# A change to a kernel

A Trainium2 kernel in raw Bass. Each change is traced through the code before it is run; then its result is given, and at the end why.

## The inputs

From the reference program:

~~~python
kernel_name = 'mk_vit_tower_cls_d1_tok_img256_84b0ac'
~~~

The reference program's inputs, by name, type and shape:

~~~text
x: float32 [16, 512, 512, 1]
cls_tok: float32 [1, 1, 256]
L0_tok_pos_emb: float32 [4096, 64]
L0_tok_dense_w: float32 [256, 256]
L0_tok_dense_b: float32 [256]
L0_attn_W_Q: float32 [256, 256]
L0_attn_W_K: float32 [256, 256]
L0_attn_W_V: float32 [256, 256]
L0_ffn_router_w: float32 [8, 256]
L0_ffn_w1: float32 [8, 256, 256]
L0_ffn_b1: float32 [8, 256]
L0_ffn_w2: float32 [8, 256, 256]
L0_ffn_b2: float32 [8, 256]
~~~

## The kernel

This version passes the check below. Parts that the changes do not touch are left out, as marked.

~~~python
from contextlib import ExitStack
import numpy as np
import concourse.bass as bass
from concourse import mybir
F32 = mybir.dt.float32
F32R = mybir.dt.float32r
U32 = mybir.dt.uint32
I32 = mybir.dt.int32
BF16 = mybir.dt.bfloat16
ALU = mybir.AluOpType
ACT = mybir.ActivationFunctionType
AX = mybir.AxisListType
P = 128
IMG, PATCH = 512, 16
B = 16
D = 256
KC = D // P
S = (IMG // PATCH) ** 2
TILES = 4
W = TILES * P
NJ = S // W
NB = B * NJ
E = 8
GAMMA = 0.96875
DECAY = GAMMA ** P
EPS = 1e-5
TOKENS = B * (S + 1)
DX = D + E
QKV = 2 * KC * D + KC * DX
REC = D + 16
AT_SHARE, AT_ROW = D, D + E
REGION = TOKENS + W
DUMMY = E
NX = (2 * TOKENS + E * (W - 1)) // W
STEPS = 4
NX = -(-NX // STEPS) * STEPS
MIN_X = -(-2 * TOKENS // W)
MOST = -(-TOKENS // W)
SCATTERS = 16 * 2 * TILES
ADDS = 16 * TILES
PADS = 16 * (NX - MIN_X + 2 + -(-(NX - MIN_X) // 2) + E)
def vit_kernel(nc, x_fm, pos_fm, dense_w, dense_b, bias_cols, cls_rows, wq, wk, wv, router_fm, w1, b1_fm, w2, b2,
               rope, mask, ident, iota, before, rows, cls_row, pad_row, starts, steps, numbers, adds_before, odd_rows, out):
    assert NX - MOST > 0
    records = nc.dram_tensor("records", [E * REGION + NX * W, REC], F32, kind="Internal").ap()
    top = ExitStack()
    with top:
        def sem(name):
            return top.enter_context(nc.semaphore(name))
        def wait(eng, s, value):
            if not isinstance(value, int) or value > 0:
                eng.wait_ge(s, value)
        def sb(name, shape, dt=F32):
            return top.enter_context(nc.sbuf_tensor(name, shape, dt))
        pair = [top.enter_context(nc.psum_tensor(f"pair{n}", [P, 2, 512], F32)) for n in range(4)]
        raw = sb("raw", [P, E, 2, KC, D])
        expert_of = sb("expert_of", [P, NX], I32)
        record_of = sb("record_of", [P, NX], I32)
        adds_due = sb("adds_due", [P, NX], I32)
        pad = sb("pad", [P, TILES, REC])
        ident_sb = sb("ident_sb", [P, P])
        scattered = [sem(f"scattered{j}") for j in range(NJ)]
        cls_scattered, pads_stored = sem("cls_scattered"), sem("pads_stored")
        arrivals = [(s, SCATTERS * B) for s in scattered] + [(cls_scattered, 32), (pads_stored, PADS)]
        phase1(nc, sem, wait, pair, raw, expert_of, record_of, pad, ident_sb, scattered, cls_scattered, pads_stored,
               records, x_fm, pos_fm, dense_w, dense_b, bias_cols, cls_rows,
               wq, wk, wv, router_fm, w1, w2, rope, mask, ident, iota, before, rows, cls_row, pad_row, starts, steps,
               numbers, adds_before, odd_rows, adds_due, out)
        phase2(nc, sem, wait, pair, raw, expert_of, record_of, adds_due, ident_sb, arrivals, records, b1_fm, b2, out)
def phase1(nc, sem, wait, pair, raw, expert_of, record_of, pad, ident_sb, scattered, cls_scattered, pads_stored,
           records, x_fm, pos_fm, dense_w, dense_b, bias_cols, cls_rows,
# ... lines 72 to 74 left out
    with ctx:
        def sb(name, shape, dt=F32):
            return ctx.enter_context(nc.sbuf_tensor(name, shape, dt))
# ... lines 78 to 127 left out
        def query_key(buf):
            return buf[:, 0:2 * KC * D].rearrange("p (m k n) -> p m k n", m=2, k=KC)
        def value(buf):
            return buf[:, 2 * KC * D:QKV].rearrange("p (k n) -> p k n", k=KC)
# ... lines 132 to 153 left out
        fuller = sb("fuller", [P, E, MOST])
        blocks_of = sb("blocks_of", [P, E])
        blocks_to = sb("blocks_to", [P, E])
        ones = sb("ones", [P, E])
        past, past_blocks = (buf[:, 0, :, :].rearrange("p a n -> p (a n)")[:, 0:NX * E]
                             .rearrange("p (x e) -> p x e", e=E) for buf in (by_cos, by_sin))
        short, early = (buf[:, 1, :, :].rearrange("p a n -> p (a n)")[:, 0:NB * E]
                        .rearrange("p (x e) -> p x e", e=E) for buf in (by_cos, by_sin))
        expert_f = sb("expert_f", [P, NX])
        skipped = sb("skipped", [P, NX])
        real_expert = sb("real_expert", [P, NX])
        stays = sb("stays", [P, NX])
        has_round = sb("has_round", [P, NX])
        adds_before_sb = sb("adds_before_sb", [P, NX])
        record_f = sb("record_f", [P, NX])
        end_of = sb("end_of", [P, E], I32)
        ends = sb("ends", [P, NB, E])
        odd_rows_sb = sb("odd_rows_sb", [P, TILES, REC - D], I32)
        full_at = sb("full_at", [P, E])
        last_at = sb("last_at", [P, E])
        first_block = sb("first_block", [P, E])
        last_block = sb("last_block", [P, E])
        clear = sb("clear", [P, E + 1])
        clear_step = sb("clear_step", [P, E])
        apart_x = sb("apart_x", [P, NX])
# ... lines 179 to 224 left out
        EARLY, LATE = 10 * 16, 12 * 16
        ROUTE = 9
        PLACE = 5
        def parity(j, d):
            return (j + d) % NJ
        def image(i, j, d):
            return i + (j + d) // NJ
        def lives(i, j, d):
            return not isinstance(i, int) or 0 <= NJ * i + j + d < NB
        def own(i, j, d=0):
            return NJ * i + j + d + 1
        def both(i, j, d=0):
            return own(i, j, d) + 1
        def states_through(i, j, d=0):
            last = NJ * TILES - 1
            return last * image(i, j, d) + (last if parity(j, d) == NJ - 1 else TILES * (parity(j, d) + 1))
        def state_tiles(j):
            return range(TILES - 1 if j == NJ - 1 else TILES)
        def wait_apart(eng, s, count):
            eng.wait_ge(s, count)
            eng.sem_inc(apart, 1)
        def first_turn(i, j):
            return isinstance(i, int) and i == j == 0
        def schedule(eng, turn):
            for i in range(2):
                for j in range(NJ):
                    turn(i, j)
            with eng.Fori(2, B - 1) as i:
                for j in range(NJ):
                    turn(i, j)
            for i in (B - 1, B):
                for j in range(NJ):
                    turn(i, j)
# ... lines 258 to 271 left out
            def load_x(i, j):
                wait(sp, x_hi_done, own(i, j, -1))
                wait(sp, x_lo_done, own(i, j, -1))
                sp.dma_start(x_sb[:, :, :], x_fm[bass.ds(NJ * i + j, 1)].rearrange("a p k t -> (a p) k t"))\
                    .then_inc(x_loaded, 16)
            def store_r(i, j):
                sp.wait_ge(r_done, both(i, j))
                sp.dma_start(out[bass.ds(i * (S + 1) + 1 + j * W, W)].rearrange("(c p) n -> p c n", p=P),
                             r_sb[:, j, :, :]).then_inc(r_stored[j], 16)
# ... lines 281 to 305 left out
            def turn(i, j):
                if lives(i, j, 2):
                    load_x(image(i, j, 2), j)
                if lives(i, j, -1):
                    store_r(image(i, j, -1), parity(j, -1))
# ... lines 311 to 322 left out
        def _(pe):
            def split_product(dst, x, w, x_stationary, low_ready=None):
                passes = [(k, 0, b) for k in range(KC) for b in (1, 0)] + [(k, 1, 0) for k in range(KC)]
                for n, (k, a, b) in enumerate(passes):
                    if a == 1 and k == 0 and low_ready:
                        low_ready()
                    lhs, rhs = (x[a](k), w[b](k)) if x_stationary else (w[b](k), x[a](k))
                    mm = pe.matmul(dst, lhs, rhs, start=(n == 0), stop=(n == len(passes) - 1))
                return mm
            def own_bank(buf_a, buf_b, c):
                return (buf_a if c < 2 else buf_b)[:, c % 2, 0:DX]
            def half_bank(buf, c, width=D):
                return buf[:, c // 2, (c % 2) * D:(c % 2) * D + width]
            def transpose_tiles(src, dst, ready, base, tiles, done):
                for k in range(KC):
                    for c in range(tiles):
                        if k == 0:
                            pe.wait_ge(ready, base + c + 1)
                        mm = pe.transpose(dst[:, k, c * P:(c + 1) * P], src[:, c, k * P:(k + 1) * P], ident_sb[:, :])
                    mm.then_inc(done, 1)
# ... lines 343 to 353 left out
            def transpose_a(i, j):
                wait(pe, h1_done, 2 * both(i, j, -2))
                pe.wait_ge(h0_done, 2 * own(i, j))
                for k in range(KC):
                    for c in range(TILES):
                        mm = pe.transpose(pair[3][:, k, c * P:(c + 1) * P], h0[:, j, c, k * P:(k + 1) * P],
                                          ident_sb[:, :])
                    mm.then_inc(at_mm, 1)
            def features(i, j, m):
                dst, done = ((pair[0], q_mm), (pair[1], k_mm))[m]
                x = (lambda k: a_hi[:, k, :]), (lambda k: a_lo[:, k, :])
                if m == 1:
                    wait(pe, z_done, states_through(i, j, -2) + 2 if lives(i, j, -1) else 0)
                    pe.wait_ge(a_hi_done, 2 * both(i, j))
                else:
# ... lines 369 to 372 left out
                for f in range(KC):
                    w = [lambda k, half=half: query_key(half)[:, m, k, f * P:(f + 1) * P]
                         for half in (qkv_hi, qkv_lo)]
                    low_ready = (lambda: pe.wait_ge(a_lo_done, 2 * both(i, j))) if m == 1 and f == 0 else None
                    split_product(dst[:, f, :], x, w, False, low_ready).then_inc(done, 1)
            def values(i, j):
                wait(pe, z_done, states_through(i, j, -1))
                for c in range(TILES):
                    x = [lambda k, half=half: half[:, k, c * P:(c + 1) * P] for half in (a_hi, a_lo)]
                    w = [lambda k, half=half: value(half)[:, k, :] for half in (qkv_hi, qkv_lo)]
                    mm = split_product(own_bank(pair[2], pair[3], c), x, w, True)
                    if c % 2:
                        mm.then_inc(v_mm, 1)
            def scores(i, j):
                pe.wait_ge(rope_done, 2 * own(i, j))
                wait(pe, h1_done, 2 * both(i, j, -1) if lives(i, j, -1) else 0)
                for c in range(TILES):
                    for k in range(KC):
# ... lines 391 to 402 left out
            def state_steps(i, j):
                for c in state_tiles(j):
                    if c == 1:
                        pe.wait_ge(p_done, own(i, j))
                        pe.wait_ge(placed, 1 if first_turn(i, j) else both(i, j, -2))
                    elif c == 3:
                        pe.wait_ge(z_done, states_through(i, j, -1) + 1)
# ... lines 410 to 430 left out
            def cls_logits():
                transpose_tiles(rec[:, 1, :, :], pair[0], normed, 0, 1, nt_mm)
                pe.wait_ge(nt_done, 2)
                for k in range(KC):
                    mm = pe.matmul(pair[0][:, 0, 0:E], nt_sb[:, k, :], router_sb[:, k, :], start=(k == 0),
                                   stop=(k == KC - 1))
                mm.then_inc(lg_mm, 1)
# ... lines 438 to 470 left out
            def router_columns(dst, turned):
                for k in range(KC):
                    for j in range(KC):
                        mm = pe.matmul(dst[:, k * E:(k + 1) * E], turned[:, j, k * P:(k + 1) * P], router_c[:, j, :],
                                       start=(j == 0), stop=(j == KC - 1))
                return mm
# ... lines 477 to 483 left out
            def position(part):
                for c in range(TILES):
                    at = (part * TILES + c) * P
                    for k in range(KC):
                        mm = pe.matmul(own_bank(pair[1], pair[2], c), pos_sb[:, k, at:at + P], dense_sb[:, k, :],
                                       start=(k == 0), stop=(k == KC - 1))
                mm.then_inc(posw_mm, 1)
# ... lines 491 to 528 left out
            def turn(i, j):
                if lives(i, j, 0):
                    features(i, j, 1)
                    values(i, j)
                if first_turn(i, j):
                    cls_logits()
                if lives(i, j, 0):
                    features(i, j, 0)
                if lives(i, j, -1):
                    retention(image(i, j, -1), parity(j, -1))
                if lives(i, j, 1):
                    project(image(i, j, 1), parity(j, 1))
                if first_turn(i, j):
                    pe.wait_ge(route, ROUTE)
                    pe.wait_ge(rope_mult, 1)
                    ranks(B)
                if lives(i, j, -2):
                    pe.wait_ge(route, ROUTE * both(i, j, -2))
                    pe.wait_ge(placed, both(i, j, -3))
                    if lives(i, j, -1):
                        pe.wait_ge(h1_done, 2 * both(i, j, -1))
                    else:
                        pe.wait_ge(z_done, (NJ * TILES - 1) * B)
                    ranks(P)
                if lives(i, j, 0):
                    scores(i, j)
                if lives(i, j, 1):
                    transpose_a(image(i, j, 1), parity(j, 1))
                if lives(i, j, 0):
                    state_steps(i, j)
# ... lines 559 to 561 left out
            def copy_banks(dst, src, need, count, done):
                for m in range(2):
                    act.wait_ge(need, count + m + 1)
                    act.activation(dst(m), src[:, m, :], ACT.Copy).then_inc(done, 1)
            def high_x(i, j):
                act.wait_ge(x_loaded, 16 * own(i, j))
                wait(act, h0_mm, 2 * own(i, j, -1))
                wait(act, x_lo_done, own(i, j, -1))
                act.activation(x_hi[:, :, :], x_sb[:, :, :], ACT.Copy).then_inc(x_hi_done, 1)
            def split_a(i, j):
                wait(act, q_mm, 2 * own(i, j, -1))
                copy_banks(lambda m: a_hi[:, m, :], pair[3], at_mm, 2 * both(i, j, -1), a_hi_done)
            def copy_v(i, j):
                wait(act, o_mm, 2 * own(i, j, -2))
                for m, buf in enumerate((pair[2], pair[3])):
                    act.wait_ge(v_mm, 2 * own(i, j, -1) + m + 1)
                    act.activation(v_sb[:, j, 2 * m:2 * m + 2, :], buf[:, :, 0:DX], ACT.Copy).then_inc(v_done, 1)
# ... lines 579 to 588 left out
            def second_norm(i, j):
                wait(act, scattered[j], SCATTERS * i)
                if isinstance(i, int) and i == j == 0:
                    act.wait_ge(cls_scattered, 32)
                act.wait_ge(shift_done, 2 * own(i, j))
                for c in range(TILES):
                    act.activation(rec[:, j, c, 0:D], h1[:, c, 0:D], ACT.Identity, bias=shift[:, c:c + 1],
                                   scale=rstd[1][:, c:c + 1]).then_inc(normed, 1)
            def residual(i, j):
                wait(act, r_stored[j], 16 * i)
                if isinstance(i, int) and i == j == 0:
                    act.wait_ge(cls_stored, 16)
                for c in range(TILES):
                    ins = act.activation(r_sb[:, j, c, :], h1[:, c, 0:D], ACT.Identity, bias=shift[:, c:c + 1],
                                         scale=keep[:, c:c + 1])
                ins.then_inc(r_done, 1)
            def exps(tiles, turn_no):
                act.wait_ge(below_done, turn_no + 1)
                act.activation(expo[:, 0:tiles, :], below[:, 0:tiles, :], ACT.Exp).then_inc(expo_done, 1)
# ... lines 608 to 634 left out
            def turn(i, j):
                if lives(i, j, 0):
                    copy_v(i, j)
                if first_turn(i, j):
                    exps(1, 0)
                if lives(i, j, -2):
                    exps(TILES, both(i, j, -3))
                if lives(i, j, 0):
                    copy_kt(i, j)
                if lives(i, j, 1):
                    split_a(image(i, j, 1), parity(j, 1))
                if lives(i, j, -1):
                    second_norm(image(i, j, -1), parity(j, -1))
                if lives(i, j, 2):
                    high_x(image(i, j, 2), j)
                if lives(i, j, -1):
                    residual(image(i, j, -1), parity(j, -1))
            schedule(act, turn)
        @block.vector
        def _(dve):
            def take_moments(which, src, tiles, turn_no):
                for c in range(tiles):
                    ins = dve.bn_stats(stats[which][:, c, :], src[:, c, 0:D])
                ins.then_inc(stats_done[which], 1)
                wait_apart(dve, stats_done[which], turn_no + 1)
                for c in range(tiles):
                    ins = dve.bn_aggr(moments[which][:, c, :], stats[which][:, c, :])
                ins.then_inc(moments_done[which], 1)
            def norm_cls(which, src, dst, scale, done):
                dve.wait_ge(moments_done[which], 1)
                dve.wait_ge(rstd_done[which], 1)
                dve.tensor_scalar(dst, src, moments[which][:, 0, 0:1], scale, ALU.subtract, ALU.mult).then_inc(done, 1)
            def add_position(i, j):
                wait(dve, h1_done, 2 * both(i, j, -2))
                for m, buf in enumerate((pair[0], pair[2])):
                    dve.wait_ge(h0_mm, 2 * own(i, j, -1) + m + 1)
                    at = j * TILES + 2 * m
                    dve.tensor_tensor(h0[:, j, 2 * m:2 * m + 2, :], buf[:, :, 0:DX], posw[:, at:at + 2, :], ALU.add)\
                        .then_inc(h0_done, 1)
            def first_moments(i, j):
                dve.wait_ge(h0_done, 2 * own(i, j))
                take_moments(0, h0[:, j, :, :], TILES, both(i, j, -1))
            def take_key_scale(i, j):
                dve.wait_ge(rstd_done[0], both(i, j))
                dve.tensor_tensor(key_scale[:, j, :], first_rstd[:, j, :], first_rstd[:, j, :], ALU.mult)\
                    .then_inc(scale_done, 1)
            def low_x(i, j):
                dve.wait_ge(x_hi_done, own(i, j))
                wait(dve, h0_mm, 2 * own(i, j, -1))
                dve.tensor_tensor(x_lo[:, :, :], x_sb[:, :, :], x_hi[:, :, :].bitcast(F32), ALU.subtract)\
                    .then_inc(x_lo_done, 1)
            def low_a(i, j):
                wait(dve, q_mm, 2 * own(i, j, -1))
                for m in range(2):
                    dve.wait_ge(a_hi_done, 2 * both(i, j, -1) + m + 1)
                    dve.tensor_tensor(a_lo[:, m, :], pair[3][:, m, :], a_hi[:, m, :].bitcast(F32), ALU.subtract)\
                        .then_inc(a_lo_done, 1)
            def rotate(i, j, m):
                src, mm, tables = ((pair[1], k_mm, 2), (pair[0], q_mm, 0))[m]
                wait(dve, rope_done, 2 * own(i, j, -1) - 1 + m)
                dve.wait_ge(mm, 2 * own(i, j))
                for dst, table in ((by_cos, tables), (by_sin, tables + 1)):
                    ins = dve.tensor_tensor(dst[:, m, :, :], src[:, :, :],
                                            rope_sb[:, table, j:j + 1, :].to_broadcast([P, 2, W]), ALU.mult)
                ins.then_inc(rope_mult, 1)
# ... lines 700 to 707 left out
            def states(i, j, tiles):
                for c in tiles:
# ... lines 710 to 713 left out
                    dve.scalar_tensor_tensor(z_sb[:, n + 1, :, :], z_sb[:, n, :, :], DECAY, pair[c % 3][:, :, 0:DX],
                                             ALU.mult, ALU.add).then_inc(z_done, 1)
            def after_retention(i, j):
                dve.wait_ge(r_done, both(i, j, -1))
# ... lines 718 to 725 left out
            def take_shift(i, j):
                dve.wait_ge(rstd_done[1], both(i, j))
                wait(dve, r_done, both(i, j, -1))
                dve.tensor_scalar(keep[:, :], rstd[1][:, :], 1.0, None, ALU.add).then_inc(shift_done, 1)
                dve.scalar_tensor_tensor(shift[:, :], moments[1][:, :, 0], -1.0, rstd[1][:, :], ALU.mult, ALU.mult)\
                    .then_inc(shift_done, 1)
            def take_logits(turn_no):
                dve.wait_ge(rstd_done[1], turn_no + 1)
                dve.tensor_tensor(lg[:, :, :], h1[:, :, D:DX], rstd[1][:, :].unsqueeze(2).to_broadcast([P, TILES, E]),
                                  ALU.mult).then_inc(lg_done, 1)
            def take_cls_logits():
                dve.wait_ge(lg_mm, 1)
                dve.tensor_copy(lg[:, 0, :], pair[0][:, 0, 0:E]).then_inc(cls_lg_done, 1)
                dve.wait_ge(cls_lg_done, 1)
                dve.tensor_copy(lg[:, 0, :], lg[:, 0, :]).then_inc(lg_done, 1)
            def router(tiles, turn_no, j):
                T = slice(0, tiles)
                shape = [P, tiles, E]
                landed = [ROUTE * turn_no]
                def step(ins):
                    ins.then_inc(route, 1)
                    landed[0] = landed[0] + 1
                def steps_landed():
                    dve.wait_ge(route, landed[0])
                wait_apart(dve, lg_done, turn_no + 1)
# ... lines 751 to 788 left out
            def keep_ends(i, j):
                dve.wait_ge(placed, both(i, j))
                dve.tensor_copy(ends[:, bass.ds(NJ * i + j, 1), :], free[:, :].unsqueeze(1))
# ... lines 792 to 800 left out
            def output_rows(i, j):
                dve.tensor_copy(rec[:, j, :, AT_ROW:AT_ROW + 1].bitcast(U32), rows_sb[:, j, :].unsqueeze(2))\
                    .then_inc(row_done, 1)
                dve.wait_ge(row_done, 2 * own(i, j, -1) + 1)
                dve.tensor_scalar(rows_sb[:, j, :], rows_sb[:, j, :], float(S + 1), None, ALU.add).then_inc(row_done, 1)
            dve.memset(mean_sb[:, :], 1.0 / D).then_inc(mean_set, 1)
            dve.memset(half[:, :], -0.5).then_inc(half_set, 1)
# ... lines 808 to 837 left out
            def add_bias(part):
                dve.wait_ge(posw_mm, part + 1)
                for m in range(2):
                    at = part * TILES + 2 * m
                    ins = dve.tensor_tensor(posw[:, at:at + 2, :], pair[1 + m][:, :, 0:DX],
                                            bias_sb[:, :].unsqueeze(1).to_broadcast([P, 2, DX]), ALU.add)
                ins.then_inc(posw_done, 1)
# ... lines 845 to 865 left out
            dve.wait_ge(cls_qkv, 3)
            dve.tensor_tensor(qk0, q0, k0, ALU.mult).then_inc(cls_score, 1)
            dve.wait_ge(cls_score, 1)
            dve.tensor_reduce(s0[:, :], qk0, AX.X, ALU.add).then_inc(cls_score, 1)
# ... lines 870 to 876 left out
            def turn(i, j):
                if lives(i, j, 1):
                    low_x(image(i, j, 1), parity(j, 1))
                if lives(i, j, 0):
                    rotate(i, j, 0)
                if lives(i, j, -2):
                    take_logits(both(i, j, -3))
                    wait(dve, scattered[j], SCATTERS * image(i, j, -2))
                    if isinstance(i, int) and i == 1 and j == 0:
                        dve.wait_ge(cls_scattered, 32)
                    router(TILES, both(i, j, -3), j)
                    output_rows(image(i, j, -2), j)
                if first_turn(i, j):
                    take_cls_logits()
                if lives(i, j, 0):
                    rotate(i, j, 1)
                    take_key_scale(i, j)
                if first_turn(i, j):
                    router(1, 0, 1)
                    take_ranks(0)
                    places(0, 1)
                if lives(i, j, -1):
                    after_retention(image(i, j, -1), parity(j, -1))
                if lives(i, j, 1):
                    add_position(image(i, j, 1), parity(j, 1))
                if lives(i, j, -2):
                    take_ranks(both(i, j, -3))
                    places(both(i, j, -3), j)
                if lives(i, j, 0):
                    masked(i, j)
                if lives(i, j, -1):
                    take_shift(image(i, j, -1), parity(j, -1))
                if lives(i, j, 0):
                    states(i, j, state_tiles(j)[:2])
                if lives(i, j, 1):
                    low_a(image(i, j, 1), parity(j, 1))
                if lives(i, j, 0):
                    states(i, j, state_tiles(j)[2:])
                if lives(i, j, -2):
                    keep_ends(image(i, j, -2), j)
                if lives(i, j, 1):
                    first_moments(image(i, j, 1), parity(j, 1))
            schedule(dve, turn)
            made = [0]
            def step(ins):
                ins.then_inc(table, 1)
                made[0] += 1
            def steps_landed():
                dve.wait_ge(table, made[0])
            def by_expert(buf, n):
                return buf[:, :].unsqueeze(1).to_broadcast([P, n, E])
# ... lines 928 to 946 left out
            step(dve.tensor_reduce(first_block[:, :], short[:, :, :].rearrange("p n e -> p e n"), AX.X, ALU.add))
            steps_landed()
            step(dve.tensor_reduce(last_block[:, :], early[:, :, :].rearrange("p n e -> p e n"), AX.X, ALU.add))
            steps_landed()
            step(dve.tensor_tensor(clear[:, 1:E], first_block[:, 1:], last_block[:, :E - 1], ALU.is_lt))
            step(dve.memset(clear[:, E:], 1.0))
            steps_landed()
            step(dve.tensor_tensor(clear_step[:, :], clear[:, 1:], clear[:, :E], ALU.subtract))
            steps_landed()
            step(dve.tensor_tensor(past[:, :, :], numbers_sb[:, :].unsqueeze(2).to_broadcast([P, NX, E]),
                                   by_expert(blocks_to, NX), ALU.is_ge))
            steps_landed()
            step(dve.tensor_reduce(expert_f[:, :], past[:, :, :], AX.X, ALU.add))
            step(dve.tensor_tensor(past_blocks[:, :, :], past[:, :, :], by_expert(blocks_of, NX), ALU.mult))
            steps_landed()
            step(dve.tensor_reduce(skipped[:, :], past_blocks[:, :, :], AX.X, ALU.add))
            steps_landed()
            step(dve.tensor_tensor(past_blocks[:, :, :], past[:, :, :], by_expert(clear_step, NX), ALU.mult))
            steps_landed()
            step(dve.tensor_reduce(apart_x[:, :], past_blocks[:, :, :], AX.X, ALU.add))
            step(dve.tensor_tensor(skipped[:, :], numbers_sb[:, :], skipped[:, :], ALU.subtract))
            steps_landed()
            step(dve.tensor_scalar(skipped[:, :], skipped[:, :], float(W), None, ALU.mult))
            steps_landed()
            step(dve.scalar_tensor_tensor(record_f[:, :], expert_f[:, :], float(REGION), skipped[:, :], ALU.mult,
                                          ALU.add))
            step(dve.tensor_scalar(real_expert[:, :], expert_f[:, :], float(E - 1), None, ALU.min))
            step(dve.tensor_tensor(stays[:, 1:], expert_f[:, 1:], expert_f[:, :NX - 1], ALU.is_equal))
            step(dve.tensor_scalar(has_round[:, :], adds_before_sb[:, :], float(ADDS), None, ALU.is_gt))
            steps_landed()
            step(dve.tensor_tensor(stays[:, 1:], stays[:, 1:], apart_x[:, 1:], ALU.max))
            steps_landed()
            step(dve.tensor_tensor(stays[:, 1:], stays[:, 1:], has_round[:, 1:], ALU.mult))
            steps_landed()
            step(dve.scalar_tensor_tensor(stays[:, 1:], stays[:, 1:], -float(ADDS), adds_before_sb[:, 1:], ALU.mult,
                                          ALU.add))
            steps_landed()
            step(dve.tensor_copy(adds_due[:, 1:], stays[:, 1:]))
            step(dve.tensor_copy(record_of[:, :], record_f[:, :]))
            step(dve.tensor_copy(expert_of[:, :], real_expert[:, :]))
            steps_landed()
        @block.gpsimd
        def _(pool):
            def inverse_deviation(which, tiles, turn_no, dst):
                wait_apart(pool, moments_done[which], turn_no + 1)
                pool.tensor_scalar(var_eps[which][:, 0:tiles], moments[which][:, 0:tiles, 1], EPS, None, ALU.add)\
                    .then_inc(var_done[which], 1)
                pool.wait_ge(var_done[which], turn_no + 1)
                pool.tensor_tensor(dst[:, 0:tiles], var_eps[which][:, 0:tiles], half[:, 0:tiles], ALU.pow)\
                    .then_inc(rstd_done[which], 1)
            def rotate(i, j, m):
                if m == 1:
                    wait(pool, o_mm, 2 * own(i, j, -2))
                    dst = q_sb[:, j, :, :]
                else:
                    wait(pool, kt_mm, 2 * own(i, j, -1))
                    dst = k_sb[:, :, :]
                pool.wait_ge(rope_mult, 2 * own(i, j, -1) + m + 1)
                pool.tensor_tensor(dst[:, 0, :], by_cos[:, m, 0, :], by_sin[:, m, 1, :], ALU.subtract)
                pool.tensor_tensor(dst[:, 1, :], by_cos[:, m, 1, :], by_sin[:, m, 0, :], ALU.add)\
                    .then_inc(rope_done, 1)
            def scatter(i, j, tiles):
                wait_apart(pool, row_done, 2 * own(i, j, -1) + 1)
                wait_apart(pool, place_steps, PLACE * both(i, j))
                for c in tiles:
                    for n in range(2):
                        pool.indirect_dma_start(
                            records, bass.IndirectOffsetOnAxis(ap=place_of[:, j, n, c:c + 1], axis=0),
                            rec[:, j, c, :], None).then_inc(scattered[j], 16)
            pool.wait_ge(half_set, 1)
            inverse_deviation(0, 1, 0, first_rstd[:, 1, :])
            pool.wait_ge(split_hi, 1)
            pool.tensor_tensor(qkv_lo[:, :], qkv_sb, qkv_hi[:, :].bitcast(F32), ALU.subtract).then_inc(qkv_split, 1)
            inverse_deviation(0, TILES, 1, first_rstd[:, 0, :])
            inverse_deviation(1, 1, 0, rstd[1])
            pool.wait_ge(normed, 1)
            pool.tensor_tensor(r_sb[:, 1, 0, :], h1[:, 0, 0:D], rec[:, 1, 0, 0:D], ALU.add).then_inc(r_done, 1)
            def turn(i, j):
                if lives(i, j, 0):
                    rotate(i, j, 0)
                if lives(i, j, 0):
                    rotate(i, j, 1)
                if first_turn(i, j):
                    pool.wait_ge(place_steps, PLACE)
                    for n in range(2):
                        pool.indirect_dma_start(records, bass.IndirectOffsetOnAxis(ap=place_of[0:B, 1, n, 0:1], axis=0),
                                                rec[0:B, 1, 0, :], None).then_inc(cls_scattered, 16)
                if lives(i, j, -3):
                    scatter(image(i, j, -3), parity(j, -3), range(TILES // 2, TILES))
                if lives(i, j, -1):
                    inverse_deviation(1, TILES, both(i, j, -2), rstd[1])
                if lives(i, j, -2):
                    scatter(image(i, j, -2), j, range(TILES // 2))
                if lives(i, j, 1):
                    inverse_deviation(0, TILES, both(i, j, 0), first_rstd[:, parity(j, 1), :])
            schedule(pool, turn)
            scatter(B - 1, NJ - 1, range(TILES // 2, TILES))
def phase2(nc, sem, wait, pair, raw, expert_of, record_of, adds_due, ident_sb, arrivals, records, b1_fm,
           b2, out):
    ctx = ExitStack()
    with ctx:
        def sb(name, shape, dt=F32):
            return ctx.enter_context(nc.sbuf_tensor(name, shape, dt))
        SIDE = 2 * KC * D
# ... lines 1051 to 1060 left out
        y_full = sb("y_full", [P, TILES, D])
        g_hi = sb("g_hi", [P, 2, KC, W], F32R)
        g_lo = sb("g_lo", [P, 2, KC, W], F32R)
        apart = sem("apart_p2")
        small_in, w_hi_done = sem("small_in"), sem("w_hi_done")
        w_lo_done, w_lo_pool = sem("w_lo_done"), sem("w_lo_pool")
        x_loaded = [sem(f"records_in{n}") for n in range(STEPS)]
        t_mm, x_hi_done, x_lo_done = sem("t_mm"), sem("x_hi_done"), sem("x_lo_done")
        w1_here, share_here = sem("w1_here"), sem("share_here")
        h_mm, gelu_done, g_hi_done, g_lo_done = sem("h_mm"), sem("gelu_done"), sem("g_hi_done"), sem("g_lo_done")
        y_mm, y_full_done, y_done = sem("y_mm"), sem("y_full_done"), sem("y_done")
        added = [sem(f"added{n}") for n in range(STEPS)]
        POOLS = 5
        def w_lo(eng, n):
            e, m = n // 2, n % 2
            half = m * SIDE + KC * D
            eng.wait_ge(w_hi_done, n + 1)
            return eng.tensor_tensor(every[:, e, half:half + KC * D], raw[:, e, m, :, :].rearrange("p k n -> p (k n)"),
                                     every[:, e, m * SIDE:half].bitcast(F32), ALU.subtract)
        def hidden(j):
            return pair[1 + 2 * (j % 2)]
        def own(i, j, d=0):
            return STEPS * i + j + d + 1
        def lives(i, j, d):
            return not isinstance(i, int) or 0 <= STEPS * i + j + d < NX
        def at(i, j, d):
            return i + (j + d) // STEPS, (j + d) % STEPS
        def expert(eng, i, j):
            return nc.values_load(expert_of[0:1, bass.ds(STEPS * i + j, 1)], engines=[eng.engine], min_val=0,
                                  max_val=E - 1)
        def schedule(eng, turn):
            for j in range(STEPS):
                turn(0, j)
            with eng.Fori(1, NX // STEPS - 1) as i:
                for j in range(STEPS):
                    turn(i, j)
            for j in range(STEPS):
                turn(NX // STEPS - 1, j)
        block = ctx.enter_context(nc.Block())
        @block.sync
        def _(sp):
            def load(i, j):
                wait(sp, t_mm, 2 * own(i, j, -STEPS))
                wait(sp, share_here, own(i, j, -STEPS))
                first = nc.values_load(record_of[0:1, bass.ds(STEPS * i + j, 1)], engines=[sp.engine], min_val=0,
                                       max_val=E * REGION + (NX - 1) * W)
                sp.dma_start(x_in[:, j, :, :], records[bass.ds(first, W)].rearrange("(p c) n -> p c n", p=P))\
                    .then_inc(x_loaded[j], 16)
            for dst, src in ((b2_sb[:, :, :], b2), (b1_sb[:, :, :], b1_fm)):
                sp.dma_start(dst, src).then_inc(small_in, 16)
            for s, count in arrivals:
                sp.wait_ge(s, count)
            for j in range(STEPS):
                load(0, j)
            def turn(i, j):
                if lives(i, j, STEPS):
                    load(*at(i, j, STEPS))
            schedule(sp, turn)
            for j in range(STEPS):
                sp.wait_ge(added[j], ADDS * (NX // STEPS))
        @block.tensor
        def _(pe):
            def transposes(i, j):
                pe.wait_ge(x_loaded[j], 16 * (i + 1))
                wait(pe, x_lo_done, 2 * own(i, j, -1))
                for k in range(KC):
                    for c in range(TILES):
                        mm = pe.transpose(pair[0][:, k, c * P:(c + 1) * P], x_in[:, j, c, k * P:(k + 1) * P],
                                          ident_sb[:, :])
                    mm.then_inc(t_mm, 1)
            def first(i, j):
                o = j % 2
                pe.wait_ge(w1_here, own(i, j))
                pe.wait_ge(x_hi_done, 2 * own(i, j))
                pe.wait_ge(x_lo_done, 2 * own(i, j))
                wait(pe, g_lo_done, 2 * own(i, j, -2))
                w = w1_sb[:, o, :].rearrange("p (h k n) -> p h k n", h=2, k=KC)
                for f in range(KC):
                    n = 0
                    for k in range(KC):
                        for h, x in ((1, x_hi), (0, x_lo), (0, x_hi)):
                            mm = pe.matmul(hidden(j)[:, f, :], w[:, h, k, f * P:(f + 1) * P], x[:, o, k, :],
                                           start=(n == 0), stop=(n == 3 * KC - 1))
                            n += 1
                    mm.then_inc(h_mm, 1)
            def second(i, j):
                o = j % 2
                e = expert(pe, i, j)
                pe.wait_ge(g_lo_done, 2 * own(i, j))
                wait(pe, y_full_done, 2 * own(i, j, -1))
                for c in range(TILES):
                    dst = pair[2][:, c // 2, (c % 2) * D:(c % 2) * D + D]
                    n = 0
                    for k in range(KC):
                        for x, h in ((g_hi, 1), (g_lo, 0), (g_hi, 0)):
                            part = SIDE + (h * KC + k) * D
                            w = every[:, bass.ds(e, 1), part:part + D].rearrange("p a n -> p (a n)")
                            mm = pe.matmul(dst, x[:, o, k, c * P:(c + 1) * P], w, start=(n == 0),
                                           stop=(n == 3 * KC - 1))
                            n += 1
                    if c % 2:
                        mm.then_inc(y_mm, 1)
            transposes(0, 0)
            pe.wait_ge(w_lo_done, 2 * E - POOLS)
            pe.wait_ge(w_lo_pool, POOLS)
            transposes(0, 1)
            first(0, 0)
            def turn(i, j):
                if lives(i, j, 2):
                    transposes(*at(i, j, 2))
                if lives(i, j, 1):
                    first(*at(i, j, 1))
                second(i, j)
            schedule(pe, turn)
        @block.scalar
        def _(act):
            def high_x(i, j):
                wait(act, h_mm, 2 * own(i, j, -2))
                for k in range(KC):
                    act.wait_ge(t_mm, 2 * own(i, j, -1) + k + 1)
                    act.activation(x_hi[:, j % 2, k, :], pair[0][:, k, :], ACT.Copy).then_inc(x_hi_done, 1)
            def take_w1(i, j):
                e = expert(act, i, j)
                wait(act, h_mm, 2 * own(i, j, -2))
                act.sem_inc(apart, 1)
                act.activation(w1_sb[:, j % 2, :], every[:, bass.ds(e, 1), 0:SIDE].rearrange("p a n -> p (a n)")
                               .bitcast(F32), ACT.Copy).then_inc(w1_here, 1)
            def gelu(i, j):
                e = expert(act, i, j)
                for f in range(KC):
                    act.wait_ge(h_mm, 2 * own(i, j, -1) + f + 1)
                    act.activation(hidden(j)[:, f, :], hidden(j)[:, f, :], ACT.Gelu,
                                   bias=b1_sb[:, bass.ds(e, 1), f:f + 1].rearrange("p a n -> p (a n)"))\
                        .then_inc(gelu_done, 1)
            def high_g(i, j):
                wait(act, y_mm, 2 * own(i, j, -2))
                for f in range(KC):
                    act.wait_ge(gelu_done, 2 * own(i, j, -1) + f + 1)
                    act.activation(g_hi[:, j % 2, f, :], hidden(j)[:, f, :], ACT.Copy).then_inc(g_hi_done, 1)
            def weigh(i, j):
                act.wait_ge(share_here, own(i, j))
                wait(act, added[j], ADDS * i)
                for c in range(TILES):
                    if c % 2 == 0:
                        act.wait_ge(y_full_done, 2 * own(i, j, -1) + c // 2 + 1)
                    ins = act.activation(y_sb[:, j, c, :], y_full[:, c, :], ACT.Copy, scale=share[:, j, c:c + 1])
                ins.then_inc(y_done, 1)
            for e in range(E):
                for m in range(2):
                    act.activation(every[:, e, m * SIDE:m * SIDE + KC * D],
                                   raw[:, e, m, :, :].rearrange("p k n -> p (k n)"), ACT.Copy).then_inc(w_hi_done, 1)
            act.wait_ge(small_in, 16 * 2)
            high_x(0, 0)
            act.wait_ge(w_lo_done, 2 * E - POOLS)
            act.wait_ge(w_lo_pool, POOLS)
            take_w1(0, 0)
            take_w1(0, 1)
            high_x(0, 1)
            gelu(0, 0)
            high_g(0, 0)
            def turn(i, j):
                if lives(i, j, 2):
                    high_x(*at(i, j, 2))
                    take_w1(*at(i, j, 2))
                if lives(i, j, -1):
                    weigh(*at(i, j, -1))
                if lives(i, j, 1):
                    gelu(*at(i, j, 1))
                    high_g(*at(i, j, 1))
            schedule(act, turn)
            weigh(NX // STEPS - 1, STEPS - 1)
        @block.vector
        def _(dve):
            def low_x(i, j):
                wait(dve, h_mm, 2 * own(i, j, -2))
                for k in range(KC):
                    dve.wait_ge(x_hi_done, 2 * own(i, j, -1) + k + 1)
                    dve.tensor_tensor(x_lo[:, j % 2, k, :], pair[0][:, k, :], x_hi[:, j % 2, k, :].bitcast(F32),
                                      ALU.subtract).then_inc(x_lo_done, 1)
            def take_share(i, j):
                e = expert(dve, i, j)
                dve.wait_ge(x_loaded[j], 16 * (i + 1))
                wait(dve, y_done, own(i, j, -STEPS))
                wait(dve, added[j], ADDS * i)
                dve.sem_inc(apart, 1)
                dve.tensor_copy(share[:, j, :].unsqueeze(2), x_in[:, j, :, bass.ds(AT_SHARE + e, 1)])
                dve.tensor_copy(row_of[:, j, :].unsqueeze(2), x_in[:, j, :, AT_ROW:AT_ROW + 1].bitcast(U32))\
                    .then_inc(share_here, 1)
            def low_g(i, j):
                o = j % 2
                wait(dve, y_mm, 2 * own(i, j, -2))
                for f in range(KC):
                    dve.wait_ge(g_hi_done, 2 * own(i, j, -1) + f + 1)
                    dve.tensor_tensor(g_lo[:, o, f, :], hidden(j)[:, f, :], g_hi[:, o, f, :].bitcast(F32),
                                      ALU.subtract).then_inc(g_lo_done, 1)
            def add_b2(i, j):
                e = expert(dve, i, j)
                wait(dve, y_done, own(i, j, -1))
                for m in range(2):
                    dve.wait_ge(y_mm, 2 * own(i, j, -1) + m + 1)
                    dve.tensor_tensor(y_full[:, 2 * m:2 * m + 2, :], pair[2][:, m, :].rearrange("p (c n) -> p c n", n=D),
                                      b2_sb[:, bass.ds(e, 1), :].to_broadcast([P, 2, D]), ALU.add)\
                        .then_inc(y_full_done, 1)
            for n in range(POOLS, 2 * E):
                w_lo(dve, n).then_inc(w_lo_done, 1)
            dve.wait_ge(small_in, 16 * 2)
            low_x(0, 0)
            dve.wait_ge(w_lo_done, 2 * E - POOLS)
            dve.wait_ge(w_lo_pool, POOLS)
            low_x(0, 1)
            take_share(0, 0)
            low_g(0, 0)
            def turn(i, j):
                if lives(i, j, -1):
                    add_b2(*at(i, j, -1))
                if lives(i, j, 2):
                    low_x(*at(i, j, 2))
                if lives(i, j, 1):
                    low_g(*at(i, j, 1))
                    take_share(*at(i, j, 1))
            schedule(dve, turn)
            add_b2(NX // STEPS - 1, STEPS - 1)
        @block.gpsimd
        def _(pool):
            for n in range(POOLS):
                w_lo(pool, n).then_inc(w_lo_pool, 1)
            def turn(i, j):
                if lives(i, j, -2):
                    pool.wait_ge(added[(j - 2) % STEPS], ADDS * (at(i, j, -2)[0] + 1))
                if lives(i, j, -1):
                    due = nc.values_load(adds_due[0:1, bass.ds(STEPS * i + j, 1)], engines=[pool.engine], min_val=1,
                                         max_val=ADDS * (NX // STEPS))
                    pool.wait_ge(added[(j - 1) % STEPS], due)
                pool.wait_ge(y_done, own(i, j))
                pool.sem_inc(apart, 1)
                for c in range(TILES):
                    pool.indirect_dma_start(
                        out, bass.IndirectOffsetOnAxis(ap=row_of[:, j, c:c + 1], axis=0),
                        y_sb[:, j, c, :], None, compute_op=ALU.add).then_inc(added[j], 16)
            schedule(pool, turn)
_INS = ("x_fm", "pos_fm", "dense_w", "dense_b", "bias_cols", "cls_rows", "wq", "wk", "wv", "router_fm", "w1", "b1_fm", "w2",
        "b2", "rope", "mask", "ident", "iota", "before", "rows", "cls_row", "pad_row", "starts", "steps", "numbers",
        "adds_before", "odd_rows")
def _patches(img):
    n, g = img.shape[0], IMG // PATCH
    return img.reshape(n, g, PATCH, g, PATCH).transpose(0, 2, 4, 1, 3).reshape(n, D, S)
def _tables():
    inv_freq = (np.float32(1.0) / np.float32(10000.0) ** (np.arange(0, D, 2, dtype=np.float32) / np.float32(D)))
    angle = (inv_freq[:, None] * np.arange(1, S + 1, dtype=np.float32)[None, :]).astype(np.float64)
    at = np.arange(S) % P
    grow, fall = GAMMA ** (at + 1.0), GAMMA ** (P - 1.0 - at)
    rope = np.stack([np.cos(angle) * grow, np.sin(angle) * grow, np.cos(angle) * fall, np.sin(angle) * fall], axis=1)
    j, i = np.arange(P)[:, None], np.arange(P)[None, :]
    mask = np.where(j <= i, GAMMA ** -float(P), 0.0)
    t = np.arange(P)
    f32 = np.float32
    return {
        "rope": rope.reshape(P, 4, NJ, W).astype(np.float32),
        "mask": mask.astype(np.float32),
        "ident": np.eye(P, dtype=np.float32),
        "iota": np.broadcast_to(np.arange(E, dtype=np.float32), (P, E)),
        "before": np.stack([t[:, None] < t[None, :], np.ones((P, P))], axis=1).astype(f32),
        "rows": (1 + np.arange(NJ)[:, None] * W + np.arange(TILES)[None, :] * P + t[:, None, None]).astype(f32),
        "cls_row": ((t % B) * (S + 1)).astype(f32)[:, None],
        "pad_row": (TOKENS + np.arange(W).reshape(P, TILES)).astype(f32),
        "starts": np.broadcast_to(np.arange(E, dtype=f32) * REGION, (P, E)),
        "steps": np.broadcast_to(np.arange(MOST, dtype=f32) * W, (P, MOST)),
        "numbers": np.broadcast_to(np.arange(NX, dtype=f32), (P, NX)),
        "odd_rows": np.where(np.arange(REC - D) == AT_ROW - D,
                             TOKENS + W + np.arange(W).reshape(P, TILES, 1), 0).astype(np.int32),
        "adds_before": np.broadcast_to(((np.arange(NX) - 1) // STEPS + 1).astype(f32) * ADDS, (P, NX)),
    }
def kernel(**inputs):
    import numpy as _np
    import concourse.bacc as _bacc
    from concourse import mybir as _mybir
    from concourse.bass_utils import run_bass_kernel_spmd as _run
    a = {k: _np.asarray(v) for k, v in inputs.items()}
    halves = _np.concatenate([_np.arange(0, D, 2), _np.arange(1, D, 2)])
    x = _patches(a["x"].reshape(B, IMG, IMG)).reshape(B, KC, P, NJ, W).transpose(0, 3, 2, 1, 4).reshape(NB, P, KC, W)
    g = IMG // 8
    pos = a["L0_tok_pos_emb"].reshape(g, g, 8, 8).transpose(0, 2, 1, 3).reshape(1, IMG, IMG)
    given = {
        "x_fm": x,
        "pos_fm": _patches(pos)[0].reshape(KC, P, S).transpose(1, 0, 2),
        "dense_w": a["L0_tok_dense_w"],
        "bias_cols": _np.broadcast_to(a["L0_tok_dense_b"].reshape(KC, P).T[:, :, None], (P, KC, P)),
        "dense_b": _np.broadcast_to(a["L0_tok_dense_b"], (P, D)),
        "cls_rows": _np.broadcast_to(a["cls_tok"].reshape(1, D), (P, D)),
        "wq": a["L0_attn_W_Q"][:, halves],
        "wk": a["L0_attn_W_K"][:, halves],
        "wv": a["L0_attn_W_V"],
        "router_fm": a["L0_ffn_router_w"].T.reshape(KC, P, E).transpose(1, 0, 2),
        "w1": a["L0_ffn_w1"],
        "b1_fm": a["L0_ffn_b1"].reshape(E, KC, P).transpose(2, 0, 1),
        "w2": a["L0_ffn_w2"],
        "b2": _np.broadcast_to(a["L0_ffn_b2"], (P, E, D)),
        **_tables(),
    }
    nc = _bacc.Bacc("TRN2", target_bir_lowering=False, num_devices=1)
    arrays, args = {}, {}
    for name in _INS:
        v = _np.ascontiguousarray(given[name])
        arrays[name] = v
        args[name] = nc.dram_tensor(name, v.shape, _mybir.dt.from_np(v.dtype), kind="ExternalInput").ap()
    out = nc.dram_tensor("out", (TOKENS + 2 * W, D), _mybir.dt.float32, kind="ExternalOutput").ap()
    vit_kernel(nc, out=out, **args)
    r = _run(nc, [arrays], core_ids=[0])
    return r.results[0]["out"][:TOKENS].reshape(B, S + 1, D)
~~~

## The check

Each version is built for the chip and then run in the instruction-level simulator with its race detector on. The run must end, and the outputs must be finite and agree with the reference within bounds. A version can fail by a data race, a semaphore race, a deadlock, NaN or inf, wrong values, a read of memory that it has not written, or a refusal by the build. The simulator fills memory that was never written with NaN and refuses most reads of bytes that still belong to an earlier tile.

## Change 1, to the kernel above

~~~diff
--- before.py
+++ after.py
@@ -38,6 +38,7 @@
 MOST = -(-TOKENS // W)
 SCATTERS = 16 * 2 * TILES
 ADDS = 16 * TILES
+OPENED = 16
 PADS = 16 * (NX - MIN_X + 2 + -(-(NX - MIN_X) // 2) + E)
 def vit_kernel(nc, x_fm, pos_fm, dense_w, dense_b, bias_cols, cls_rows, wq, wk, wv, router_fm, w1, b1_fm, w2, b2,
                rope, mask, ident, iota, before, rows, cls_row, pad_row, starts, steps, numbers, adds_before, odd_rows, out):
@@ -163,7 +164,6 @@
         skipped = sb("skipped", [P, NX])
         real_expert = sb("real_expert", [P, NX])
         stays = sb("stays", [P, NX])
-        has_round = sb("has_round", [P, NX])
         adds_before_sb = sb("adds_before_sb", [P, NX])
         record_f = sb("record_f", [P, NX])
         end_of = sb("end_of", [P, E], I32)
@@ -972,11 +972,8 @@
                                           ALU.add))
             step(dve.tensor_scalar(real_expert[:, :], expert_f[:, :], float(E - 1), None, ALU.min))
             step(dve.tensor_tensor(stays[:, 1:], expert_f[:, 1:], expert_f[:, :NX - 1], ALU.is_equal))
-            step(dve.tensor_scalar(has_round[:, :], adds_before_sb[:, :], float(ADDS), None, ALU.is_gt))
             steps_landed()
             step(dve.tensor_tensor(stays[:, 1:], stays[:, 1:], apart_x[:, 1:], ALU.max))
-            steps_landed()
-            step(dve.tensor_tensor(stays[:, 1:], stays[:, 1:], has_round[:, 1:], ALU.mult))
             steps_landed()
             step(dve.scalar_tensor_tensor(stays[:, 1:], stays[:, 1:], -float(ADDS), adds_before_sb[:, 1:], ALU.mult,
                                           ALU.add))
@@ -1070,6 +1067,7 @@
         h_mm, gelu_done, g_hi_done, g_lo_done = sem("h_mm"), sem("gelu_done"), sem("g_hi_done"), sem("g_lo_done")
         y_mm, y_full_done, y_done = sem("y_mm"), sem("y_full_done"), sem("y_done")
         added = [sem(f"added{n}") for n in range(STEPS)]
+        opened = nc.dram_tensor("opened", [STEPS, P], F32, kind="Internal").ap()
         POOLS = 5
         def w_lo(eng, n):
             e, m = n // 2, n % 2
@@ -1117,7 +1115,7 @@
                     load(*at(i, j, STEPS))
             schedule(sp, turn)
             for j in range(STEPS):
-                sp.wait_ge(added[j], ADDS * (NX // STEPS))
+                sp.wait_ge(added[j], OPENED + ADDS * (NX // STEPS))
         @block.tensor
         def _(pe):
             def transposes(i, j):
@@ -1199,7 +1197,7 @@
                     act.activation(g_hi[:, j % 2, f, :], hidden(j)[:, f, :], ACT.Copy).then_inc(g_hi_done, 1)
             def weigh(i, j):
                 act.wait_ge(share_here, own(i, j))
-                wait(act, added[j], ADDS * i)
+                wait(act, added[j], OPENED + ADDS * i if lives(i, j, -STEPS) else 0)
                 for c in range(TILES):
                     if c % 2 == 0:
                         act.wait_ge(y_full_done, 2 * own(i, j, -1) + c // 2 + 1)
@@ -1241,7 +1239,7 @@
                 e = expert(dve, i, j)
                 dve.wait_ge(x_loaded[j], 16 * (i + 1))
                 wait(dve, y_done, own(i, j, -STEPS))
-                wait(dve, added[j], ADDS * i)
+                wait(dve, added[j], OPENED + ADDS * i if lives(i, j, -STEPS) else 0)
                 dve.sem_inc(apart, 1)
                 dve.tensor_copy(share[:, j, :].unsqueeze(2), x_in[:, j, :, bass.ds(AT_SHARE + e, 1)])
                 dve.tensor_copy(row_of[:, j, :].unsqueeze(2), x_in[:, j, :, AT_ROW:AT_ROW + 1].bitcast(U32))\
@@ -1284,12 +1282,16 @@
         def _(pool):
             for n in range(POOLS):
                 w_lo(pool, n).then_inc(w_lo_pool, 1)
+            for n in range(STEPS):
+                pool.dma_start(opened[n:n + 1, :], ident_sb[0:1, :]).then_inc(added[n], OPENED)
+            for n in range(STEPS):
+                pool.wait_ge(added[n], OPENED)
             def turn(i, j):
                 if lives(i, j, -2):
-                    pool.wait_ge(added[(j - 2) % STEPS], ADDS * (at(i, j, -2)[0] + 1))
+                    pool.wait_ge(added[(j - 2) % STEPS], OPENED + ADDS * (at(i, j, -2)[0] + 1))
                 if lives(i, j, -1):
-                    due = nc.values_load(adds_due[0:1, bass.ds(STEPS * i + j, 1)], engines=[pool.engine], min_val=1,
-                                         max_val=ADDS * (NX // STEPS))
+                    due = nc.values_load(adds_due[0:1, bass.ds(STEPS * i + j, 1)], engines=[pool.engine], min_val=OPENED,
+                                         max_val=OPENED + ADDS * (NX // STEPS))
                     pool.wait_ge(added[(j - 1) % STEPS], due)
                 pool.wait_ge(y_done, own(i, j))
                 pool.sem_inc(apart, 1)
@@ -1328,7 +1330,7 @@
         "numbers": np.broadcast_to(np.arange(NX, dtype=f32), (P, NX)),
         "odd_rows": np.where(np.arange(REC - D) == AT_ROW - D,
                              TOKENS + W + np.arange(W).reshape(P, TILES, 1), 0).astype(np.int32),
-        "adds_before": np.broadcast_to(((np.arange(NX) - 1) // STEPS + 1).astype(f32) * ADDS, (P, NX)),
+        "adds_before": np.broadcast_to(((np.arange(NX) - 1) // STEPS + 1).astype(f32) * ADDS + OPENED, (P, NX)),
     }
 def kernel(**inputs):
     import numpy as _np
~~~

### Trace

1. The hunks in order.
 - A constant `OPENED = 16` is added.
 - The SBUF buffer `has_round` is dropped from phase 1.
 - Its compare step, its multiply step and one `steps_landed()` are dropped from the table code that makes `stays`.
 - A DRAM tensor `opened` [4, 128] F32 is created in phase 2.
 - SP's last wait on `added[j]` grows by 16.
 - `weigh` (Activation) waits for `OPENED + ADDS * i`, or for nothing when no block lies four back.
 - `take_share` (Vector) gets the same wait.
 - Pool issues four plain DMAs from `ident_sb` into `opened`, each incrementing `added[n]` by 16, then waits for each. Its x-2 wait and the upper bound of `due` move by 16; the lower bound of `due` goes from 1 to `OPENED`.
 - The `adds_before` table grows by 16.

2. Sizes. TOKENS = 16·1025 = 16400, W = 512, NX = 36888 // 512 = 72, which 4 divides, so there are 18 rounds. ADDS = 64. Each semaphore `added[n]` should end at 16 + 64·18 = 1168, and SP waits for `OPENED + ADDS * (NX // STEPS)` = 1168. Block 71 uses semaphore 3 in round 17, so all four reach 1168 exactly.

3. Table code. Is there a read before its write after the removal? The order is now: `is_equal` into `stays`, landed, `max` with `apart_x`, landed, `scalar_tensor_tensor` with -64 and `adds_before_sb`, landed, copy to `adds_due`. Each reader of `stays` still has a landed wait between it and the writer. `made[0]` counts only issued steps, so dropping two steps lowers both sides together. The removed wait belonged to the removed multiply. No printed line reads `has_round` any more.

4. Values of `due`. `adds_before` is 16 + 64·((x-1)//4 + 1). For x = 1 to 4 that is 80, for x = 5 it is 144, for x = 71 it is 16 + 64·18 = 1168. With `stays` = 1 the results are 16, 80 and 1104. `apart_x` is a sum of `clear_step` over passed experts, which telescopes to a 0/1 flag if `clear[:, 0]`, set in unseen lines, is one too; `stays` is then 0 or 1. The range 16..1168 matches `min_val=OPENED` and `max_val=OPENED + ADDS * 18` = 1168. Column 0 holds no computed value, but `turn(0, 0)` skips the load because `lives(0, 0, -1)` is false. All values are exact in fp32.

5. What does `has_round` guard, and does its loss break an order? Formerly x = 1..4 always waited for 64, so block x-1 was complete. Now x = 1 with `stays` waits for 16 on `added[0]`, and the adds of blocks 0 and 1 are in flight together. The Trainium skill's DMA page warns that an accumulate loses another write to the same bytes in between. Two adjacent blocks of one expert hold different tokens, because a token's two records go to two experts' regions. In the first round padding rows stand only past an expert's own records. The `apart_x` case (first block of e before the last block of e-1 in token order) does not depend on the round number; rounds 1 and later already rely on it. The computation behind it is partly left out (`places`, lines 928 on), and no part of its meaning refers to the first round. Rows stay disjoint.

6. Distance two. Turn x waits for x-2: at x = 2 `added[0]` ≥ 16 + 64·1 = 80; at x = 4 (i=1, j=0), `at` gives i-1, so `added[2]` ≥ 80, block 2; at x = 6, `added[0]` ≥ 16 + 64·2 = 144, block 4; at x = 71, block 69 in round 17 gives `added[1]` ≥ 1168. Each is the full count, so at most two neighbouring blocks overlap.

7. Can a wait on `added` be met by the wrong increments? The opening DMA and the adds share a semaphore, which the DMA page warns about when two are in flight together. Pool runs `pool.wait_ge(added[n], OPENED)` for all four before any turn, so the opening 16 have landed before the first add is issued. After that, `due` = 16 on `added[0]` at x = 1 is a value Pool has itself already seen, whatever block 0's adds contribute. At x = 5, `due` = 80 was seen at x = 2. Neither is a partial count used as completion.

8. Other engines' waits. `take_share` for block 4 comes through `at(0, 3, 1)` = (1, 0), `lives(1, 0, -4)` true: `added[0]` ≥ 80. Block 4's adds need this engine's work first, so 80 is met only by the opening DMA plus all four of block 0's. For `weigh`, round 0 with integer i yields 0 and no wait. The loop's first trip calls `at(i, 0, -1)` = (i-1, 3) with a symbolic i, so `lives` is true and the wait is 16 + 64·0 = 16 on `added[3]`. Does that hang? Pool's opening DMAs depend only on five `w_lo` steps gated by `w_hi_done`, which Activation issues at its start. It is met, and block 3's adds cannot be in flight yet, since they await this `weigh`. A middle trip, block 20 (i=5, j=0), waits for 16 + 320 = 336, which is blocks 0, 4, 8, 12, 16: five rounds. Correct. The int-plus-expression form also occurs as `AT_SHARE + e`.

9. The opening DMA's operands. Source `ident_sb[0:1, :]` is [1, 128] F32 in SBUF, destination `opened[n:n+1, :]` is [1, 128] F32 in DRAM: same dtype, contiguous, 512 bytes, incremented by 16. SBUF and DRAM are both reachable from Pool's queue. `ident_sb` lives in the outer stack; it is filled in phase 1 and used there by the transposes on TensorE. The load and its wait are in lines left out. Phase 2 reads it on PE, and `raw` on Pool, with no fresh wait, after phase 1's block has ended. Nobody writes `ident_sb` in phase 2. The four rows of `opened` are disjoint and never read.

10. Deadlock over the adds. Block x's adds need `y_done` for x; `weigh` of x needs block x-4's adds, which Pool issued earlier. Pool's x-2 and x-1 waits name only earlier issues. There is no cycle, and the final 1168 is reachable.

11. Weighing. Every consumer of `added` that is printed was shifted by 16, including the table that feeds `due`. The riskiest new access is the overlap of blocks x-1 and x in the first round, closed by the `is_equal`/`apart_x` rule giving disjoint rows and by Pool's x-2 wait; the mixing of opening and add increments is closed by `pool.wait_ge(added[n], OPENED)`. The forecast is that the version passes, with residual doubt over the unseen lines that compute `clear`.

Verdict before the run: it passes the check (chance of passing: 90 in 100).

### Result

The version passed the check. It also gave the right result on a Trainium2 chip.

## Why change 1 passed

A near version failed with a semaphore race:

~~~text
SemaphoreRace: Pool (I-6919) waits for semaphore $203 added0 >= 1, which can be met by Pool (I-6897) (incremented it to 16) and also by Pool (I-6906) (incremented it to 64): on hardware the wait may pass after either.
~~~

From that version to this one (the hunks that bear on the fault; one other is left out):

~~~diff
--- before.py
+++ after.py
@@ -39,4 +39,5 @@
 SCATTERS = 16 * 2 * TILES
 ADDS = 16 * TILES
+OPENED = 16
 PADS = 16 * (NX - MIN_X + 2 + -(-(NX - MIN_X) // 2) + E)
 def vit_kernel(nc, x_fm, pos_fm, dense_w, dense_b, bias_cols, cls_rows, wq, wk, wv, router_fm, w1, b1_fm, w2, b2,
@@ -978,5 +979,5 @@
                                           ALU.add))
             steps_landed()
-            step(dve.tensor_scalar(adds_due[:, 1:], stays[:, 1:], 1.0, None, ALU.max))
+            step(dve.tensor_copy(adds_due[:, 1:], stays[:, 1:]))
             step(dve.tensor_copy(record_of[:, :], record_f[:, :]))
             step(dve.tensor_copy(expert_of[:, :], real_expert[:, :]))
@@ -1067,4 +1068,5 @@
         y_mm, y_full_done, y_done = sem("y_mm"), sem("y_full_done"), sem("y_done")
         added = [sem(f"added{n}") for n in range(STEPS)]
+        opened = nc.dram_tensor("opened", [STEPS, P], F32, kind="Internal").ap()
         POOLS = 5
         def w_lo(eng, n):
@@ -1196,5 +1198,5 @@
             def weigh(i, j):
                 act.wait_ge(share_here, own(i, j))
-                wait(act, added[j], ADDS * i)
+                wait(act, added[j], OPENED + ADDS * i if lives(i, j, -STEPS) else 0)
                 for c in range(TILES):
                     if c % 2 == 0:
@@ -1238,5 +1240,5 @@
                 dve.wait_ge(x_loaded[j], 16 * (i + 1))
                 wait(dve, y_done, own(i, j, -STEPS))
-                wait(dve, added[j], ADDS * i)
+                wait(dve, added[j], OPENED + ADDS * i if lives(i, j, -STEPS) else 0)
                 dve.sem_inc(apart, 1)
                 dve.tensor_copy(share[:, j, :].unsqueeze(2), x_in[:, j, :, bass.ds(AT_SHARE + e, 1)])
@@ -1281,10 +1283,14 @@
             for n in range(POOLS):
                 w_lo(pool, n).then_inc(w_lo_pool, 1)
+            for n in range(STEPS):
+                pool.dma_start(opened[n:n + 1, :], ident_sb[0:1, :]).then_inc(added[n], OPENED)
+            for n in range(STEPS):
+                pool.wait_ge(added[n], OPENED)
             def turn(i, j):
                 if lives(i, j, -2):
-                    pool.wait_ge(added[(j - 2) % STEPS], ADDS * (at(i, j, -2)[0] + 1))
+                    pool.wait_ge(added[(j - 2) % STEPS], OPENED + ADDS * (at(i, j, -2)[0] + 1))
                 if lives(i, j, -1):
-                    due = nc.values_load(adds_due[0:1, bass.ds(STEPS * i + j, 1)], engines=[pool.engine], min_val=1,
-                                         max_val=ADDS * (NX // STEPS))
+                    due = nc.values_load(adds_due[0:1, bass.ds(STEPS * i + j, 1)], engines=[pool.engine], min_val=OPENED,
+                                         max_val=OPENED + ADDS * (NX // STEPS))
                     pool.wait_ge(added[(j - 1) % STEPS], due)
                 pool.wait_ge(y_done, own(i, j))
@@ -1325,5 +1331,5 @@
         "odd_rows": np.where(np.arange(REC - D) == AT_ROW - D,
                              TOKENS + W + np.arange(W).reshape(P, TILES, 1), 0).astype(np.int32),
-        "adds_before": np.broadcast_to(((np.arange(NX) - 1) // STEPS + 1).astype(f32) * ADDS, (P, NX)),
+        "adds_before": np.broadcast_to(((np.arange(NX) - 1) // STEPS + 1).astype(f32) * ADDS + OPENED, (P, NX)),
     }
 def kernel(**inputs):
~~~

The place most easily broken is Pool's `pool.wait_ge(added[(j - 1) % STEPS], due)` in the first round. With `has_round` gone, a block whose `stays` is 1 needs none of the previous block's adds there, so `due` is only the base of the count. In the near version that base was 0, lifted to 1 by `ALU.max` because of `min_val=1`. The message shows the effect: `added0 >= 1` could be met by one Pool increment that brought it to 16 and by another that brought it to 64. These are likely the first and last adds of block 0. The wait named a value inside a group of adds still in flight.

Here the base is 16, and it comes from a DMA of its own. `pool.wait_ge(added[n], OPENED)` stands before every turn, so the opening increment has landed before any add is issued. A later `due` of 16 repeats a value Pool has already waited for, and no add can be what meets it. All later targets are 16 + 64·r, the ends of whole rounds. The final wait is 16 + 64·18 = 1168. The rule about ambiguous waits comes from the message; the DMA skill page agrees that an intermediate value does not show which bytes have landed.

The trace in hindsight. The forecast was right. Step 7 decided it: Pool waits for all four opening DMAs before the first add, so a `due` of 16 is already met. Recounted against the code: 72 blocks, 18 rounds, `due` 80 at block 1 and 16 with `stays`, 1168 at the end, 336 for block 20. One clause of step 4 is false as worded: the sum telescopes to `clear[e] - clear[0]`, which is a 0/1 flag only if `clear[:, 0]` is 0; with 1 there it would be 0 or -1. Its conclusion that `stays` is 0 or 1 holds either way, because of the `ALU.max` with the `is_equal` result. Step 4 rested on unseen lines for `clear[:, 0]`, step 5 for the meaning of `apart_x` and for the placement of records, and step 9 for the load of `ident_sb`. The pass shows no failure from these for the tested inputs; the general disjointness of rows in overlapping accumulates stays an argument from the code.

To carry over. When a semaphore wait takes its value from a table, check that the smallest value is one whose increments have been waited for before further ones are issued, not a number inside a group of DMAs in flight.
